# A change to a kernel

A Trainium2 kernel in raw Bass. Each change is traced through the code before it is run; then its result is given, and at the end why.

## The inputs

From the reference program:

~~~python
kernel_name = 'mk_gnn_ffn_d1_gnn_r32_57d9bd'
~~~

The reference program's inputs, by name, type and shape:

~~~text
x: float32 [3125, 256]
src: int32 [53125]
dst: int32 [53125]
edge_type_16: int32 [53125]
edge_weight1: float32 [53125, 1]
L0_gnn_weight: float32 [16, 256, 256]
L0_ffn_Wr: float32 [256, 8]
L0_ffn_br: float32 [8]
L0_ffn_W1: float32 [8, 256, 512]
L0_ffn_b1: float32 [8, 512]
L0_ffn_W2: float32 [8, 512, 256]
L0_ffn_b2: float32 [8, 256]
L0_ffn_gamma: float32 [256]
L0_ffn_beta: float32 [256]
~~~

## The kernel

This version passes the check below. Parts that the changes do not touch are left out, as marked.

~~~python
import numpy as np
import concourse.bass as bass
from concourse import mybir
from contextlib import ExitStack
F32 = mybir.dt.float32
F32R = mybir.dt.float32r
I32 = mybir.dt.int32
U32 = mybir.dt.uint32
ALU = mybir.AluOpType
ACT = mybir.ActivationFunctionType
AX = mybir.AxisListType
P = 128
N_NODES, D = 3125, 256
N_RELS = 16
N_EDGES = 53125
N_EXPERTS, D_FF, TOP_K = 8, 512, 2
LN_EPS = 1e-5
CAPACITY = float(-(-N_NODES * 5 // (4 * N_EXPERTS)))
KH = D // P
OFF = P // 2
NT = -(-(N_NODES + OFF) // P)
LAST = N_NODES + OFF - (NT - 1) * P
CHUNK = 512
NCH = -(-N_EDGES // CHUNK)
CT = CHUNK // P
TAIL = N_EDGES - (NCH - 1) * CHUNK
NO_NODE = 1 << 19
N_TILES = NCH * CT
GT = 3
NGR = -(-N_TILES // GT)
WINS = (11, 15, 17)
PLACE = (0, 5, 11)
# ... lines 33 to 35 left out
RN = 3 * P
RW = RN + GN
FRONT = 32
# ... lines 39 to 43 left out
def last_node(g):
    return min(PACE * g + drift(g) + GN - 1, N_NODES - 1 + GN)
# ... lines 46 to 67 stand in the diff
NF = D_FF // P
NQ = TOP_K * NF
NU = NQ // 2
ACOLS = NG * TG
KEYS = P * N_RELS
NEWTON = 11
assert NT % 2 == 1 and NG == 13
# ... lines 75 to 80 stand in the diff
        base = [16512]
        def region(nbytes):
            at = base[0]
            base[0] = at + -(-nbytes // 32) * 32
            assert base[0] <= nc.sbuf_usable_end, base[0]
            return at
        def at(name, shape, dtype, offset):
            return nc.alloc_sbuf_tensor_at(name, shape, dtype, offset=offset)
        def sb(name, shape, dtype=F32):
# ... lines 90 to 110 stand in the diff
        mean_sum = sb("mean_sum", [P, KH, NT])
        mean = sb("mean", [P, KH])
        rt = sb("rt", [1, 16, N_EXPERTS])
        warm = sb("warm", [1, 2])
# ... lines 115 to 122 left out
        stat2 = sb("stat2", [P, 2, 6])
        mv2 = sb("mv2", [P, 2, 2])
# ... lines 125 to 128 left out
        y2 = sb("y2", [P, 2])
# ... lines 130 to 144 left out
        fl_col = sb("fl_col", [P, 2])
        norm_flat = norm_col[:].rearrange("p c j -> p (c j)")
        idx_flat = idx_col[:].rearrange("p c j -> p (c j)")
# ... lines 148 to 155 stand in the diff
        src_rows = at("src_rows", [NCH, CHUNK], I32, r_rows)
        rel_rows = at("rel_rows", [NCH, CHUNK], I32, r_rows + 2048)
# ... lines 158 to 168 left out
        agg = ring[:, FRONT:FRONT + KH * N_RELS * RW].rearrange("p (h r n) -> p h r n", h=KH, r=N_RELS)
# ... lines 170 to 178 left out
        fb_agg = at("fb_agg", [P, KH, N_RELS, P], F32, r_agg)
# ... lines 180 to 185 left out
        fb_zero = at("fb_zero", [P, P], F32, r_agg + 47104)
        fb_idx = at("fb_idx", [P, CT], I32, r_agg + 47616)
        fb_stat = at("fb_stat", [P, 6], F32, r_agg + 47648)
# ... lines 189 to 194 stand in the diff
        lo = at("lo", [P, 2 * GT, D], F32R, r_edge + 18432)
        sel = at("sel", [P, 2, GT, WK], F32R, r_edge + 24576)
        w1_all = at("w1_all", [P, N_EXPERTS, KH, D_FF], F32, r_edge)
        z = at("z", [P, 2, 2, D], F32, r_edge)
        o = at("o", [P, 2, 2, D], F32, r_edge + 4096)
        ps = ctx.enter_context(nc.psum_tensor("ps", [P, 8, 512], F32))
        bank = [ps[:, i, :] for i in range(8)]
# ... lines 202 to 208 stand in the diff
        stat1_ready, mv1_ready, rstd1_ready, nb1_ready, xn_ready = (
            sem("stat1_ready"), sem("mv1_ready"), sem("rstd1_ready"), sem("nb1_ready"), sem("xn_ready"))
        xn_stored = sem("xn_stored")
        floats_ready, meta_tp, idx_ready_sem, meta_copied, dve_meta = (
            sem("floats_ready"), sem("meta_tp"), sem("idx_copied"), sem("meta_copied"), sem("dve_meta"))
        dst_ready, w0_ps, flag_cols, places_ready, keys_ready, flag_ready = (
# ... lines 215 to 218 left out
        summed, carried, evacuated, crossed = sem("summed"), sem("carried"), sem("evacuated"), sem("crossed")
        transformed = sem("transformed")
        x1_ready, stat2_ready, mv2_ready, root_ready, rec_ready, m_ready, y_ready = (
            sem("x1_ready"), sem("stat2_ready"), sem("mv2_ready"), sem("root_ready"), sem("rec_ready"),
            sem("m_ready"), sem("y_ready"))
        xl_ready, xl_tp, xlt_ready = sem("xl_ready"), sem("xl_tp"), sem("xlt_ready")
        fb_const, fb_step, fb_gathered = sem("fb_const"), sem("fb_step"), [sem(f"fb_gathered{k}") for k in range(CT)]
        fb_split_hi, fb_split_lo, fb_sel_ready, fb_summed = (
            sem("fb_split_hi"), sem("fb_split_lo"), sem("fb_sel_ready"), sem("fb_summed"))
        fb_evac, fb_transformed, fb_x, fb_ln, fb_xl, fb_tp, fb_xlt, fb_keys, fb_kept, fb_closed = (
            sem("fb_evac"), sem("fb_transformed"), sem("fb_x"), sem("fb_ln"), sem("fb_xl"), sem("fb_tp"),
            sem("fb_xlt"), sem("fb_keys"), sem("fb_kept"), sem("fb_closed"))
        mean_ready, logits_ready, route, exp_done = sem("mean_ready"), sem("logits_ready"), sem("route"), sem("exp_done")
        idx_ready = sem("idx_ready")
        w1_in_sem = sem("w1_in")
# ... lines 234 to 248 left out
        full = LAST // 16 * 16
        def tiles_of(g):
            return range(GT * g, min(GT * g + GT, N_TILES))
        def sums(g):
# ... lines 253 to 258 stand in the diff
        def flat(a):
            return a.rearrange("(c e) -> c e", e=CHUNK)
        def rows_in(t0, t1):
            return x_in[t0 * P - OFF:t1 * P - OFF, :].rearrange("(t p) d -> p t d", p=P)
        @block.sync
        def _(sp):
            for b, (t0, t1) in enumerate(XBLOCKS):
                if b == 0:
                    sp.dma_start(x[OFF:P, 0, :], x_in[0:P - OFF, :]).then_inc(x_in_sem[0], 16)
                first, end = max(t0, 1), min(t1, NT - 1)
# ... lines 269 to 271 left out
            sp.dma_start(x[full:LAST, NT - 1, :], x_in[N_NODES - LAST + full:N_NODES, :]).then_inc(x_in_sem[-1], 16)
            for b, (t0, t1) in enumerate(XBLOCKS):
                sp.wait_ge(xn_ready, t1)
                if b == 0:
# ... lines 276 to 298 stand in the diff
                sp.dma_start(w2_raw[:, k * NF:(k + 1) * NF, :], w2_in.rearrange("e (j p) d -> e p j d", p=P)[e]
                             ).then_inc(w2_got[k], 16)
                sp.dma_start(b2_pair[0:1, k, :], b2_in[bass.ds(e, 1), :]).then_inc(b2_got, 16)
            def store_out(gi, b):
                sp.wait_ge(o_ready, gi + 1)
                sp.dma_start(out[bass.ds(gi * TG - OFF, TG), :].rearrange("(s p) d -> p s d", p=P),
                             o[:, b, :, :]).then_inc(out_written[b], 16)
# ... lines 306 to 316 stand in the diff
            sp.dma_start(out[N_NODES - LAST + full:N_NODES, :], o[full:LAST, 0, 0, :]).then_inc(out_written[0], 16)
            sp.wait_ge(out_written[0], 16 * (NG // 2) + 48)
            sp.wait_ge(out_written[1], 16 * (NG // 2))
        @block.gpsimd
        def _(pool):
# ... lines 322 to 330 left out
            nc.gpsimd.memset(norm_rows[cut:NCH, :], 0.0).then_inc(rows_filled, 1)
# ... lines 332 to 337 stand in the diff
            nc.gpsimd.affine_select(out=ident[:], in_=ident[:], compare_op=ALU.not_equal, fill=1.0, base=0,
                                    pattern=[[-1, P]], channel_multiplier=1).then_inc(ident_ready, 1)
            nc.gpsimd.memset(ones[:], 1.0)
# ... lines 341 to 361 left out
            general = pool.value_load(flag[0:1, 0:1], min_val=0, max_val=1)
# ... lines 363 to 369 stand in the diff
                nc.gpsimd.tensor_copy(fb_iota[:], fb_int[:]).then_inc(fb_const, 1)
                with pool.Fori(0, NT) as t:
                    with pool.Fori(0, NCH) as c:
# ... lines 373 to 384 left out
                pool.wait_ge(fb_xlt, KH * NT + KH)
            def rstd_pool(var, out_ap, n, half, ready, step_at, count=1):
# ... lines 387 to 402 stand in the diff
            nc.gpsimd.tensor_copy(xs_hi[:, 0, :, :], acc[:, :, 0:TG]).then_inc(xshi_ready, 1)
            nc.gpsimd.tensor_copy(xs_hi[:, 1, :, :], acc[:, :, TG:2 * TG]).then_inc(xshi_ready, 1)
            for k in range(TOP_K):
                pool.wait_ge(w2hi_ready, k + 1)
                half = slice(k * NF, k * NF + NF)
                nc.gpsimd.tensor_tensor(w2_lo[:, half, :], w2_raw[:, half, :], w2_hi[:, half, :].bitcast(F32),
                                        ALU.subtract).then_inc(w2lo_ready, 1)
# ... lines 410 to 416 stand in the diff
                    pool.wait_ge(ffn1_done, gi * NU + NU)
# ... lines 418 to 426 stand in the diff
            step(2, 0)
            with pool.Fori(1, 5) as i:
# ... lines 429 to 433 left out
        def _(act):
# ... lines 435 to 441 stand in the diff
                nc.scalar.dma_start(rows[cut:end, :], flat(src[cut * CHUNK:end * CHUNK])).then_inc(here, 16)
                nc.scalar.dma_start(rows[end:NCH, 0:TAIL], src[end * CHUNK:N_EDGES].unsqueeze(0)).then_inc(here, 16)
# ... lines 444 to 476 left out
            def evacuate(gr):
                n = GN_LAST if gr == NGR - 1 else GN
                window = sums(gr)[:, :, 0:n * N_RELS].rearrange("p h (n r) -> p h r n", r=N_RELS)
# ... lines 480 to 490 stand in the diff
                                     ).then_inc(root_ready, 1)
            def keep(t):
                act.wait_ge(xl_tp, t + 1)
                for h in range(KH):
                    nc.scalar.activation(acc[:, h, t * P:(t + 1) * P], bank[6][:, h * P:(h + 1) * P], ACT.Copy,
                                         accum_out=mean_sum[:, h, t:t + 1]).then_inc(xlt_ready, 1)
            for gr in range(NGR):
# ... lines 498 to 500 left out
                for t in range(NT):
                    if gr == DONE_AT[t] + 3:
# ... lines 503 to 508 stand in the diff
                for t in range(NT):
# ... lines 510 to 523 stand in the diff
                with act.Fori(0, NT) as t:
                    with act.Fori(0, NCH) as c:
                        for k in range(CT):
# ... lines 527 to 529 left out
                            nc.scalar.activation(fb_hi[:], fb_gath[:, k, :], ACT.Copy,
                                                 scale=norm_col[:, bass.ds(c, 1), k]).then_inc(fb_split_hi, 1)
                    act.wait_ge(fb_closed, t + 1)
                    for b in range(8):
                        cols = slice(b % 4 * 32, b % 4 * 32 + 32)
# ... lines 535 to 543 stand in the diff
                                             accum_out=mean_sum[:, h, bass.ds(t, 1)]).then_inc(fb_xlt, 1)
            act.wait_ge(route, 2)
            nc.scalar.activation(rt[:, 2, :], rt[:, 0, :], ACT.Exp, bias=rt[:, 1, 0:1], accum_out=rt[:, 3, 0:1]
# ... lines 547 to 594 left out
        def _(dve):
# ... lines 596 to 732 left out
            def carry(gr):
                at0 = dve.value_load(place0[0:1, gr:gr + 1], min_val=0, max_val=RN - 1)
                dve.wait_ge(summed, gr + 1)
                dve.wait_ge(evacuated, gr)
# ... lines 737 to 753 stand in the diff
                V.bn_aggr(mv2[:, t % 2, :], stat2[:, t % 2, :]).then_inc(mv2_ready, 1)
# ... lines 755 to 764 left out
            def refined(t):
                b = slice(t % 2, t % 2 + 1)
                dve.wait_ge(m_ready, t + 1)
                V.scalar_tensor_tensor(out=y2[:, b], in0=m2[:, b], scalar=1.5, in1=rec2[:, b], op0=ALU.add,
                                       op1=ALU.mult).then_inc(y_ready, 1)
# ... lines 770 to 776 stand in the diff
                choose(gr)
# ... lines 778 to 796 left out
                for t in range(NT):
                    if gr == DONE_AT[t] + 2:
                        add_messages(t)
                    if gr == DONE_AT[t] + 3:
# ... lines 801 to 806 stand in the diff
                    if gr == DONE_AT[t] + 3:
# ... lines 808 to 814 stand in the diff
                if DONE_AT[t] + 3 >= NGR:
# ... lines 816 to 818 left out
                    refine(t)
# ... lines 820 to 825 stand in the diff
                    n[0] += 1
# ... lines 827 to 834 left out
                assert n[0] == NEWTON
            dve.wait_ge(flag_ready, 1)
# ... lines 837 to 844 stand in the diff
                    with dve.Fori(0, NCH) as c:
                        for k in range(CT):
# ... lines 847 to 851 left out
                            V.scalar_tensor_tensor(out=fb_lo[:], in0=fb_gath[:, k, :], scalar=norm_col[:, bass.ds(c, 1), k],
                                                   in1=fb_hi[:].bitcast(F32), op0=ALU.mult, op1=ALU.subtract
                                                   ).then_inc(fb_split_lo, 1)
# ... lines 855 to 861 stand in the diff
                    nop_waits(dve)
                    V.bn_stats(fb_stat[:], tile).then_inc(fb_ln, 1)
                    dve.wait_ge(fb_ln, t * (NEWTON + 3) + 2)
# ... lines 865 to 871 stand in the diff
                dve.wait_ge(fb_xlt, KH * NT + KH)
# ... lines 873 to 929 left out
            def residual(gi, b, n):
                if not isinstance(gi, int) or gi >= 2:
                    dve.wait_ge(o_ready, gi - 1)
                dve.wait_ge(xlb_ready, gi + 1)
# ... lines 934 to 940 stand in the diff
                    V.bn_stats(stat[:, s, :], z[:, b, s, :]).then_inc(stat3_ready, 1)
                dve.wait_ge(stat3_ready, gi * 2 + n)
                nop_waits(dve)
                for s in range(n):
                    last = V.bn_aggr(mv3[:, b, s, :], stat[:, s, :])
                last.then_inc(mv3_ready, 1)
            def norm_out(gi, b, n):
                dve.wait_ge(rstd3_ready, gi + 1)
                dve.wait_ge(xb_ready, gi + 1)
                for s in range(n):
                    V.scalar_tensor_tensor(out=z[:, b, s, :], in0=z[:, b, s, :], scalar=mv3[:, b, s, 0:1],
                                           in1=gamma[:], op0=ALU.subtract, op1=ALU.mult).then_inc(zg_ready, 1)
                if not isinstance(gi, int) or gi >= 2:
                    dve.wait_ge(out_written[b], gi * 8 - 8 if b else gi * 8 + 16)
                for s in range(n):
# ... lines 956 to 962 stand in the diff
            for u in range(NU):
                gelu_lo(0, 0, u)
            dve.wait_ge(b2_ps, 1)
            V.tensor_copy(b2c[:], bank[6][:, 0:D]).then_inc(b2_ready, 1)
# ... lines 967 to 988 left out
        def _(pe):
# ... lines 990 to 992 left out
            def split_product(out_ap, a_hi, a_lo, b_hi, b_lo, first, last):
                mm(out_ap, a_lo, b_hi, start=first, stop=False)
                mm(out_ap, a_hi, b_lo, start=False, stop=False)
                return mm(out_ap, a_hi, b_hi, start=False, stop=last)
# ... lines 997 to 1016 left out
            def sum_group(gr):
# ... lines 1018 to 1021 left out
                for i, j in enumerate(tiles):
                    pe.wait_ge(lo_ready, j + 1)
                    first, last = i == 0, i == len(tiles) - 1
                    n = WINS[i] * N_RELS
                    cols = slice(PLACE[i] * N_RELS, PLACE[i] * N_RELS + n)
                    for part in (hi, lo):
                        for h in range(KH):
                            done = mm(sums(gr)[:, h, cols], part[:, j % (2 * GT), h * P:(h + 1) * P],
# ... lines 1030 to 1065 stand in the diff
                if gr == 2:
# ... lines 1067 to 1077 stand in the diff
            with pe.If(general):
                pe.wait_ge(fb_const, 2)
                pe.wait_ge(xlt_ready, KH * NT + KH)
                with pe.Fori(0, NT) as t:
# ... lines 1082 to 1084 left out
                    with pe.Fori(0, NCH) as c:
                        for k in range(CT):
# ... lines 1087 to 1089 left out
                            for part in (fb_hi, fb_lo):
                                for b in range(8):
                                    h = b // 4
                                    last = mm(bank[b], part[:, h * P:(h + 1) * P], fb_sel[:, b % 4 * 512:b % 4 * 512 + 512],
                                              start=False, stop=False)
                            last.then_inc(fb_summed, 1)
                    for b in range(8):
# ... lines 1097 to 1105 stand in the diff
                        last = nc.tensor.transpose(bank[1][:, h * P:(h + 1) * P],
                                                   fb_row[:, h * P:(h + 1) * P], ident[:])
                    last.then_inc(fb_tp, 1)
            pe.wait_ge(mean_ready, 1)
            pe.wait_ge(b1t_ready, 1)
            for h in range(KH):
                last = mm(bank[5][0:1, 0:N_EXPERTS], mean[:, h:h + 1], wr[:, h, :], start=h == 0, stop=h == KH - 1)
# ... lines 1113 to 1115 left out
            def ffn1(gi, b):
                pe.wait_ge(xslo_ready, gi + 1)
                for u in range(NU):
# ... lines 1119 to 1121 left out
                    for v in range(2):
                        k, f = divmod(2 * u + v, NF)
                        for kh in range(KH):
                            cols = slice(f * P, (f + 1) * P)
# ... lines 1126 to 1157 left out
def build(nc, shapes):
    args = [nc.dram_tensor(f"in_{n}_dram", s, d, kind="ExternalInput").ap() for n, (s, d) in shapes.items()]
    args.append(nc.dram_tensor("out_0_dram", (N_NODES, D), F32, kind="ExternalOutput").ap())
# ... lines 1161 to 1169 left out
~~~

## The check

Each version is built for the chip and then run in the instruction-level simulator with its race detector on. The run must end, and the outputs must be finite and agree with the reference within bounds. A version can fail by a data race, a semaphore race, a deadlock, NaN or inf, wrong values, a read of memory that it has not written, or a refusal by the build. The simulator fills memory that was never written with NaN and refuses most reads of bytes that still belong to an earlier tile.

## Change 1, to the kernel above

~~~diff
--- before.py
+++ after.py
@@ -46,22 +46,25 @@
 GROUPS_FOR = [min([g for g in range(1, NGR) if first_node(g) + OFF >= P * (t + 1)] + [NGR]) for t in range(NT)]
 TILES_BEFORE = [max(0, int(last_node(g) + OFF - RN) // P + 1) if last_node(g) + OFF >= RN else 0 for g in range(NGR)]
 CROSSES = [int(PACE * g + drift(g) + GN + OFF) // RN > int(max(0, first_node(g)) + OFF) // RN for g in range(NGR)]
-UNITS = N_RELS * KH
-PER_GROUP = 6
+CHUNKS = ((0, 3), (3, 6), (6, 9), (9, 12), (12, 16))
+NC = len(CHUNKS)
+MOST = max(b - a for a, b in CHUNKS)
+N_CHUNKS = NT * NC
 def plan():
     at, out = 0, []
     for g in range(NGR):
-        start = at
-        while at < NT * UNITS and at - start < PER_GROUP and GROUPS_FOR[at // UNITS] < g + (at < UNITS):
-            at += 1
-        out.append((start, at))
-    out.append((at, NT * UNITS))
-    return out
-PLAN = plan()
+        ready = at < N_CHUNKS and GROUPS_FOR[at // NC] < g
+        out.append(at if ready else None)
+        at += ready
+    return out, at
+CHUNK_WITH, N_INSIDE = plan()
+LAST_CHUNKS = N_CHUNKS - NC
+AHEAD = 2
+assert LAST_CHUNKS - 2 <= N_INSIDE <= LAST_CHUNKS
 FIRST_CHECK = 20
 CHECK_TILE = next(t for t in range(NT) if GROUPS_FOR[t] > FIRST_CHECK + 12)
-DONE_AT = [next(g for g in range(NGR + 1) if PLAN[g][1] >= (t + 1) * UNITS) for t in range(NT)]
-assert all(TILES_BEFORE[g] == 0 or DONE_AT[TILES_BEFORE[g] - 1] <= g for g in range(NGR))
+DONE_AT = [CHUNK_WITH.index(t * NC + NC - 1) if t * NC + NC <= N_INSIDE else NGR for t in range(NT)]
+assert all(TILES_BEFORE[g] == 0 or DONE_AT[TILES_BEFORE[g] - 1] <= g + 1 for g in range(NGR))
 XBLOCKS = ((0, 3), (3, 8), (8, 14), (14, 19), (19, 23), (23, NT))
 TG = 2 * P
 NG = -(-NT * P // TG)
@@ -75,6 +78,8 @@
 def gnn_ffn(nc, x_in, src_in, dst_in, rel_in, norm_in, w_in, wr_in, br_in, w1_in, b1_in, w2_in, b2_in,
             gamma_in, beta_in, out):
     xn_d = nc.dram_tensor("xn_d", [NT * P - OFF, D], F32, kind="Internal").ap()
+    x1_d = nc.dram_tensor("x1_d", [NT * P, D], F32, kind="Internal").ap()
+    xl_d = nc.dram_tensor("xl_d", [NT * P, D], F32, kind="Internal").ap()
     xn_tiles = xn_d[P - OFF:, :].rearrange("(t p) d -> p t d", p=P)
     ctx = ExitStack()
     with ctx:
@@ -90,21 +95,20 @@
             return at(name, shape, dtype, region(4 * int(np.prod(shape[1:]))))
         def sem(name):
             return ctx.enter_context(nc.semaphore(name))
-        x = sb("x", [P, NT, D])
-        acc = sb("acc", [P, KH, ACOLS])
-        r_xl = region(4 * 2 * NG * D)
-        xl = at("xl", [P, 2 * NG, D], F32, r_xl)
-        r_check = r_xl + 4 * 16 * D
+        r_acc = region(4 * KH * ACOLS)
+        acc = at("acc", [P, KH, ACOLS], F32, r_acc)
+        r_check = r_acc + 4 * 12 * P
         w0 = at("w0", [P, NGR], F32, r_check)
         b1_rows = at("b1_rows", [N_EXPERTS * NF, P], F32, r_check + 576)
         fl = at("fl", [P, 2, N_TILES], F32, r_check + 1088)
-        fl_row = at("fl_row", [1, 8, NGR + 1], F32, r_check + 4416)
+        fl_row = at("fl_row", [1, 8, NGR + 1], F32, r_check + 4 * ACOLS)
+        assert 1088 + 4 * 2 * N_TILES <= 4 * 13 * P - 4 * P and 4 * 8 * (NGR + 1) <= 4 * 13 * P - 4 * P
+        xt = sb("xt", [P, 3, D])
+        xl = sb("xl", [P, 2, D])
         ident = sb("ident", [P, P])
         ones = sb("ones", [P, P])
         minus_half = sb("minus_half", [P, 6])
         eps = sb("eps", [P, 6])
-        gamma = sb("gamma", [P, D])
-        beta = sb("beta", [P, D])
         wr = sb("wr", [P, KH, N_EXPERTS])
         b1t = sb("b1t", [P, N_EXPERTS * NF])
         b1s = sb("b1s", [P, NQ])
@@ -148,8 +152,18 @@
         key_flat = key_col[:].rearrange("p c j -> p (c j)")
         r_w = region(32768)
         w = at("w", [P, N_RELS, KH, D], F32, r_w)
+        w_lo = at("w_lo", [P, N_RELS, KH, D], F32R, r_w)
         g_hi = at("g_hi", [P, 2, NQ, TG], F32R, r_w)
         g_lo = at("g_lo", [P, 2, NQ, TG], F32R, r_w + 16384)
+        r_whi = region(32768)
+        x = at("x", [P, NT, D], F32, r_whi)
+        w_hi = at("w_hi", [P, N_RELS, KH, D], F32R, r_whi)
+        gamma = at("gamma", [P, D], F32, r_whi)
+        beta = at("beta", [P, D], F32, r_whi + 1024)
+        x1_g = at("x1_g", [P, 2, 2, D], F32, r_whi + 2048)
+        xl_g = at("xl_g", [P, 2, 2, D], F32, r_whi + 6144)
+        sum_hi = sb("sum_hi", [P, 2, KH, MOST, P], F32R)
+        sum_lo = sb("sum_lo", [P, 2, KH, MOST, P], F32R)
         r_agg = region(53248)
         xn = at("xn", [P, NT, D], F32, r_agg)
         r_rows = r_agg + 4 * NT * D
@@ -189,6 +203,7 @@
         fb_mv = at("fb_mv", [P, 2], F32, r_agg + 47680)
         fb_row = at("fb_row", [P, D], F32, r_agg + 48128)
         fb_root = at("fb_root", [P, 3], F32, r_agg + 47712)
+        fb_xt = at("fb_xt", [P, D], F32, r_agg + 49152)
         r_edge = region(32768)
         gath = at("gath", [P, 4 * GT, D], F32, r_edge)
         hi = at("hi", [P, 2 * GT, D], F32R, r_edge + 12288)
@@ -202,7 +217,16 @@
         win_flat = bank[7][:, 0:N_TILES]
         x_in_sem = [sem(f"x_in{b}") for b in range(len(XBLOCKS))]
         src_here, dst_here, rel_here, norm_here = sem("src_here"), sem("dst_here"), sem("rel_here"), sem("norm_here")
-        consts_in, bc_in, w_here = sem("consts_in"), sem("bc_in"), sem("w_here")
+        consts_in, bc_in = sem("consts_in"), sem("bc_in")
+        w_here = [sem(f"w_here{c}") for c in range(NC)]
+        whi_ready, wlo_ready = sem("whi_ready"), sem("wlo_ready")
+        sumhi_ready, sumlo_ready, chunk_done = sem("sumhi_ready"), sem("sumlo_ready"), sem("chunk_done")
+        xt_here = [sem(f"xt_here{b}") for b in range(3)]
+        x1_stored = [sem(f"x1_stored{b}") for b in range(3)]
+        xl_stored = [sem(f"xl_stored{b}") for b in range(2)]
+        xt_zeroed = sem("xt_zeroed")
+        group_in = [sem("group_in0"), sem("group_in1")]
+        fb_loaded, fb_stored = sem("fb_loaded"), sem("fb_stored")
         x_zeroed, rows_filled, ident_ready = sem("x_zeroed"), sem("rows_filled"), sem("ident_ready")
         ring_zeroed = sem("ring_zeroed")
         pool_step, consts_ready = sem("pool_step"), sem("consts_ready")
@@ -253,6 +277,8 @@
             return ps[:, 2 * (g % 2):2 * (g % 2) + 2, :]
         def rows_of(t):
             return LAST if t == NT - 1 else P
+        def xt_of(t):
+            return 2 if t == NT - 1 else t % 2
         block = ctx.enter_context(nc.Block())
         def nop_waits(engine):
             engine.nop(nofuse=True)
@@ -276,23 +302,68 @@
                     sp.dma_start(xn_d[0:P - OFF, :], xn[OFF:P, 0, :]).then_inc(xn_stored, 16)
                 first = max(t0, 1)
                 sp.dma_start(xn_tiles[:, first - 1:t1 - 1, :], xn[:, first:t1, :]).then_inc(xn_stored, 16)
-            for r in range(N_RELS):
-                sp.dma_start(w[:, r, :, :], w_in[r].rearrange("(h p) o -> p h o", p=P)).then_inc(w_here, 16)
+            for c, (r0, r1) in enumerate(CHUNKS):
+                sp.dma_start(w[:, r0:r1, :, :], w_in[r0:r1].rearrange("r (h p) o -> p r h o", p=P)
+                             ).then_inc(w_here[c], 16)
             sp.dma_start(b1_rows[:], b1_in.rearrange("e (j p) -> (e j) p", p=P)).then_inc(consts_in, 16)
             sp.dma_start(wr[:], wr_in.rearrange("(h p) e -> p h e", p=P)).then_inc(consts_in, 16)
             sp.dma_start(br[:], br_in.unsqueeze(0)).then_inc(consts_in, 16)
-            sp.dma_start(gamma[:], gamma_in.unsqueeze(0).to_broadcast([P, D])).then_inc(bc_in, 16)
-            sp.dma_start(beta[:], beta_in.unsqueeze(0).to_broadcast([P, D])).then_inc(bc_in, 16)
-            sp.wait_ge(summed, NGR)
-            for e in range(N_EXPERTS):
-                sp.dma_start(w1_all[:, e, :, :], w1_in[e].rearrange("(h p) f -> p h f", p=P)).then_inc(w1_in_sem, 16)
+            sp.wait_ge(xt_zeroed, 2)
+            sp.dma_start(xt[OFF:P, 0, :], x_in[0:P - OFF, :]).then_inc(xt_here[0], 16)
+            sp.dma_start(xt[:, 1, :], x_in[P - OFF:2 * P - OFF, :]).then_inc(xt_here[1], 16)
+            sp.dma_start(xt[0:full, 2, :], x_in[N_NODES - LAST:N_NODES - LAST + full, :]).then_inc(xt_here[2], 16)
+            sp.dma_start(xt[full:LAST, 2, :], x_in[N_NODES - LAST + full:N_NODES, :]).then_inc(xt_here[2], 16)
+            def load_w1():
+                sp.wait_ge(summed, NGR)
+                for e in range(N_EXPERTS):
+                    sp.dma_start(w1_all[:, e, :, :], w1_in[e].rearrange("(h p) f -> p h f", p=P)).then_inc(w1_in_sem, 16)
+            late = next(t for t in range(NT) if DONE_AT[t] + 4 >= NGR)
+            for t in range(NT):
+                b = xt_of(t)
+                sp.wait_ge(x1_ready, t + 1)
+                sp.dma_start(x1_d[t * P:(t + 1) * P, :], xt[:, b, :]).then_inc(x1_stored[b], 16)
+                if t == late:
+                    load_w1()
+                sp.wait_ge(xl_ready, t + 1)
+                sp.dma_start(xl_d[t * P:(t + 1) * P, :], xl[:, t % 2, :]).then_inc(xl_stored[t % 2], 16)
+                if t + 2 < NT - 1:
+                    sp.wait_ge(x1_stored[b], 16 * (t // 2) + 16)
+                    sp.dma_start(xt[:, b, :], x_in[(t + 2) * P - OFF:(t + 3) * P - OFF, :]).then_inc(xt_here[b], 16)
+            sp.wait_ge(x1_stored[0], 16 * (NT // 2))
+            sp.wait_ge(x1_stored[1], 16 * (NT // 2))
+            sp.wait_ge(x1_stored[2], 16)
+            sp.wait_ge(xl_stored[0], 16 * (NT // 2) + 16)
+            sp.wait_ge(xl_stored[1], 16 * (NT // 2))
             sp.wait_ge(flag_ready, 1)
             general = sp.value_load(flag[0:1, 0:1], min_val=0, max_val=1)
             with sp.If(general):
-                sp.wait_ge(xl_ready, NT)
-                sp.dma_start(x[OFF:P, 0, :], x_in[0:P - OFF, :]).then_inc(fb_x, 16)
-                sp.dma_start(x[:, 1:NT - 1, :], rows_in(1, NT - 1)).then_inc(fb_x, 16)
-                sp.dma_start(x[0:LAST, NT - 1, :], x_in[N_NODES - LAST:N_NODES, :]).then_inc(fb_x, 16)
+                sp.wait_ge(transformed, NT)
+                sp.wait_ge(fb_const, 1)
+                for t in range(NT):
+                    r0, r1 = (OFF if t == 0 else 0), rows_of(t)
+                    first = t * P - OFF + r0
+                    sp.dma_start(fb_xt[r0:r1, :], x_in[first:first + r1 - r0, :]).then_inc(fb_loaded, 16)
+                    sp.wait_ge(fb_loaded, 16 * t + 16)
+                    sp.dma_start(x1_d[t * P:t * P + r1, :], fb_xt[0:r1, :]).then_inc(fb_stored, 16)
+                    sp.wait_ge(fb_stored, 16 * t + 16)
+                with sp.Fori(0, NT) as t:
+                    sp.wait_ge(fb_stored, t * 32 + 16 * NT)
+                    sp.dma_start(fb_xt[:], x1_d[bass.ds(t * P, P), :]).then_inc(fb_x, 16)
+                    sp.wait_ge(fb_xl, t + 1)
+                    sp.dma_start(x1_d[bass.ds(t * P, P), :], fb_xt[:]).then_inc(fb_stored, 16)
+                    sp.dma_start(xl_d[bass.ds(t * P, P), :], fb_row[:]).then_inc(fb_stored, 16)
+                sp.wait_ge(fb_stored, 48 * NT)
+                sp.wait_ge(fb_xlt, KH * NT + KH)
+            def load_group(gi, b, n):
+                rows = bass.ds(gi * TG, n * P)
+                for tile, rows_d in ((xl_g, xl_d), (x1_g, x1_d)):
+                    sp.dma_start(tile[:, b, 0:n, :], rows_d[rows, :].rearrange("(s p) d -> p s d", p=P)
+                                 ).then_inc(group_in[b], 16)
+            sp.wait_ge(transformed, NT)
+            load_group(0, 0, 2)
+            sp.dma_start(gamma[:], gamma_in.unsqueeze(0).to_broadcast([P, D])).then_inc(bc_in, 16)
+            sp.dma_start(beta[:], beta_in.unsqueeze(0).to_broadcast([P, D])).then_inc(bc_in, 16)
+            load_group(1, 1, 2)
             sp.wait_ge(idx_ready, 1)
             for k in range(TOP_K):
                 e = sp.value_load(top_i[0:1, k:k + 1], min_val=0, max_val=N_EXPERTS - 1)
@@ -306,11 +377,15 @@
             sp.wait_ge(o_ready, 1)
             sp.dma_start(out[0:P - OFF, :], o[OFF:P, 0, 0, :]).then_inc(out_written[0], 16)
             sp.dma_start(out[P - OFF:TG - OFF, :], o[:, 0, 1, :]).then_inc(out_written[0], 16)
+            load_group(2, 0, 2)
             store_out(1, 1)
+            load_group(3, 1, 2)
             with sp.Fori(1, NG // 2 - 1) as i:
                 for b in range(2):
                     store_out(2 * i + b, b)
+                    load_group(2 * i + b + 2, b, 2)
             store_out(NG - 3, 0)
+            load_group(NG - 1, 0, 1)
             store_out(NG - 2, 1)
             sp.wait_ge(o_ready, NG)
             sp.dma_start(out[N_NODES - LAST:N_NODES - LAST + full, :], o[0:full, 0, 0, :]).then_inc(out_written[0], 16)
@@ -332,6 +407,8 @@
             pool.wait_ge(rows_filled, 4)
             nc.gpsimd.memset(x[0:OFF, 0, :], 0.0).then_inc(x_zeroed, 1)
             nc.gpsimd.memset(x[:, NT - 1, :], 0.0).then_inc(x_zeroed, 1)
+            nc.gpsimd.memset(xt[0:OFF, 0, :], 0.0).then_inc(xt_zeroed, 1)
+            nc.gpsimd.memset(xt[:, 2, :], 0.0).then_inc(xt_zeroed, 1)
             nc.gpsimd.memset(eps[:], LN_EPS)
             nc.gpsimd.memset(minus_half[:], -0.5)
             after(nc.gpsimd.memset(ident[:], 0.0))
@@ -363,7 +440,7 @@
             with pool.If(general):
                 pool.wait_ge(transformed, NT)
                 pool.wait_ge(xl_ready, NT)
-                nc.gpsimd.memset(x[0:OFF, 0, :], 0.0).then_inc(x_zeroed, 1)
+                nc.gpsimd.memset(fb_xt[0:OFF, :], 0.0)
                 nc.gpsimd.memset(fb_zero[:], 0.0)
                 nc.gpsimd.iota(fb_int[:], [[1, KEYS]], base=0, channel_multiplier=0).then_inc(fb_const, 1)
                 pool.wait_ge(fb_const, 1)
@@ -387,16 +464,17 @@
                 nc.gpsimd.tensor_tensor(var_eps[:, 0:n], var, eps[:, 0:n], ALU.add).then_inc(pool_step, 1)
                 pool.wait_ge(pool_step, step_at)
                 nc.gpsimd.tensor_tensor(out_ap, var_eps[:, 0:n], half, ALU.pow).then_inc(ready, count)
-            def add_b2(gi, n):
-                cols = xl[:, bass.ds(gi * 2, n), :]
+            def add_b2(gi, b, n):
+                pool.wait_ge(group_in[b], gi * 16 + 16 if b else gi * 16 + 32)
+                cols = xl_g[:, b, 0:n, :]
                 nc.gpsimd.tensor_tensor(cols, cols, b2c[:].unsqueeze(1).to_broadcast([P, n, D]), ALU.add
                                         ).then_inc(xlb_ready, 1)
             def rstd_out(gi, b, n, step_at):
                 pool.wait_ge(mv3_ready, gi + 1)
                 rstd_pool(mv3[:, b, 0:n, 1], rstd3[:, bass.ds(gi * 2, n)], n, minus_half[:, 0:n],
                           rstd3_ready, step_at)
-            def add_beta(gi, n):
-                cols = x[:, bass.ds(gi * 2, n), :]
+            def add_beta(gi, b, n):
+                cols = x1_g[:, b, 0:n, :]
                 nc.gpsimd.tensor_tensor(cols, cols, beta[:].unsqueeze(1).to_broadcast([P, n, D]), ALU.add
                                         ).then_inc(xb_ready, 1)
             pool.wait_ge(xlt_ready, KH * NT + KH)
@@ -410,7 +488,7 @@
             pool.wait_ge(b2_ready, 1)
             pool.wait_ge(bc_in, 32)
             pool.wait_ge(xl_ready, NT)
-            add_b2(0, 2)
+            add_b2(0, 0, 2)
             base_steps = steps[0]
             def step(gi, b):
                 if not isinstance(gi, int) or gi + 2 < NG:
@@ -418,9 +496,9 @@
                     nc.gpsimd.tensor_copy(xs_hi[:, b, :, :], acc[:, :, bass.ds(gi * TG + 2 * TG, TG)]
                                           ).then_inc(xshi_ready, 1)
                 if not isinstance(gi, int) or gi + 1 < NG:
-                    add_b2(gi + 1, 1 if isinstance(gi, int) and gi + 1 == NG - 1 else 2)
+                    add_b2(gi + 1, 1 - b, 1 if isinstance(gi, int) and gi + 1 == NG - 1 else 2)
                 n = 1 if isinstance(gi, int) and gi == NG - 1 else 2
-                add_beta(gi, n)
+                add_beta(gi, b, n)
                 rstd_out(gi, b, n, gi + (base_steps + 1))
             step(0, 0)
             step(1, 1)
@@ -435,7 +513,6 @@
             act.sem_inc(gelu_done, NU)
             act.sem_inc(xlt_ready, KH)
             act.sem_inc(fb_xlt, KH)
-            act.sem_inc(fb_kept, 1)
             cut, end = NCH // 32 * 32, NCH - 1
             def load_rows(rows, src, here):
                 nc.scalar.dma_start(rows[0:cut, :], flat(src[0:cut * CHUNK])).then_inc(here, 16)
@@ -480,11 +557,27 @@
                 at0 = act.value_load(place0[0:1, gr:gr + 1], min_val=0, max_val=RN - 1)
                 act.wait_ge(carried if gr else summed, max(gr, 1))
                 if TILES_BEFORE[gr]:
-                    act.wait_ge(transformed, TILES_BEFORE[gr])
+                    act.wait_ge(sumlo_ready, NC * TILES_BEFORE[gr])
                 if CROSSES[gr]:
                     at1 = act.value_load(place1[0:1, gr:gr + 1], min_val=FRONT - GN, max_val=FRONT - 1)
                     nc.scalar.activation(agg_before[:, :, :, bass.ds(at1, n)], window, ACT.Copy).then_inc(crossed, 1)
                 nc.scalar.activation(agg[:, :, :, bass.ds(at0, n)], window, ACT.Copy).then_inc(evacuated, 1)
+            def weights_hi(c):
+                r0, r1 = CHUNKS[c]
+                act.wait_ge(w_here[c], 16)
+                nc.scalar.activation(w_hi[:, r0:r1, :, :], w[:, r0:r1, :, :], ACT.Copy).then_inc(whi_ready, 1)
+            def sums_hi(i):
+                t, c = divmod(i, NC)
+                r0, r1 = CHUNKS[c]
+                if i >= 2:
+                    act.wait_ge(chunk_done, i - 1)
+                if c == 0:
+                    act.wait_ge(evacuated, GROUPS_FOR[t])
+                if i == 0:
+                    act.wait_ge(ring_zeroed, 1)
+                col, n = t * P % RN, rows_of(t)
+                nc.scalar.activation(sum_hi[:, i % 2, :, 0:r1 - r0, 0:n], agg[:, :, r0:r1, col:col + n], ACT.Copy
+                                     ).then_inc(sumhi_ready, 1)
             def root(t):
                 act.wait_ge(mv2_ready, t + 1)
                 nc.scalar.activation(root2[:, t % 2:t % 2 + 1], mv2[:, t % 2, 1:2], ACT.Sqrt, bias=eps[:, 0:1]
@@ -503,6 +596,10 @@
                         root(t)
                 if gr > 1:
                     evacuate(gr - 2)
+                if 1 <= gr <= NC:
+                    weights_hi(gr - 1)
+                if CHUNK_WITH[gr] is not None:
+                    sums_hi(CHUNK_WITH[gr])
                 if gr == 3:
                     act.wait_ge(b1_tp, 1)
                     nc.scalar.activation(b1t[:], bank[6][:, 0:N_EXPERTS * NF], ACT.Copy).then_inc(b1t_ready, 1)
@@ -510,14 +607,20 @@
                     if gr == DONE_AT[t] + 6:
                         keep(t)
             evacuate(NGR - 2)
+            for i in range(N_INSIDE, LAST_CHUNKS):
+                sums_hi(i)
             evacuate(NGR - 1)
-            for t in range(NT):
-                if DONE_AT[t] + 3 >= NGR:
-                    root(t)
-                if t == NT - 1:
-                    nc.scalar.activation(warm[:, 0:1], ident[0:1, 0:1], ACT.Exp)
-                if DONE_AT[t] + 6 >= NGR:
-                    keep(t)
+            for c in range(NC):
+                sums_hi(LAST_CHUNKS + c)
+                for t in range(NT - 1):
+                    if c == AHEAD - 1 and DONE_AT[t] + 3 >= NGR:
+                        root(t)
+                    if c == NC - 2 and t < NT - 2 and DONE_AT[t] + 6 >= NGR:
+                        keep(t)
+            keep(NT - 2)
+            root(NT - 1)
+            nc.scalar.activation(warm[:, 0:1], ident[0:1, 0:1], ACT.Exp)
+            keep(NT - 1)
             act.wait_ge(flag_ready, 1)
             general = act.value_load(flag[0:1, 0:1], min_val=0, max_val=1)
             with act.If(general):
@@ -535,9 +638,6 @@
                         last = nc.scalar.activation(fb_agg[:, b // 4, :, cols],
                                                     bank[b].rearrange("p (n r) -> p r n", r=N_RELS), ACT.Copy)
                     last.then_inc(fb_evac, 1)
-                    act.wait_ge(fb_xl, t + 1)
-                    nc.scalar.activation(xl[:, bass.ds(t, 1), :].rearrange("p a d -> p (a d)"), fb_row[:], ACT.Copy
-                                         ).then_inc(fb_kept, 1)
                     act.wait_ge(fb_tp, t + 1)
                     for h in range(KH):
                         nc.scalar.activation(acc[:, h, bass.ds(t * P, P)], bank[1][:, h * P:(h + 1) * P], ACT.Copy,
@@ -737,17 +837,31 @@
                 node = sums(gr)[:, :, 0:N_RELS]
                 V.tensor_tensor(node, node, agg[:, :, :, bass.ds(at0, 1)].rearrange("p h r n -> p h (r n)"), ALU.add
                                 ).then_inc(carried, 1)
+            def weights_lo(c):
+                r0, r1 = CHUNKS[c]
+                dve.wait_ge(whi_ready, c + 1)
+                V.tensor_tensor(w_lo[:, r0:r1, :, :], w[:, r0:r1, :, :], w_hi[:, r0:r1, :, :].bitcast(F32), ALU.subtract
+                                ).then_inc(wlo_ready, 1)
+            def sums_lo(i):
+                t, c = divmod(i, NC)
+                r0, r1 = CHUNKS[c]
+                dve.wait_ge(sumhi_ready, i + 1)
+                col, n = t * P % RN, rows_of(t)
+                V.tensor_tensor(sum_lo[:, i % 2, :, 0:r1 - r0, 0:n], agg[:, :, r0:r1, col:col + n],
+                                sum_hi[:, i % 2, :, 0:r1 - r0, 0:n].bitcast(F32), ALU.subtract).then_inc(sumlo_ready, 1)
             def add_messages(t):
                 dve.wait_ge(transformed, t + 1)
                 n = rows_of(t)
                 if t == CHECK_TILE:
                     V.tensor_scalar(flag[:, 0:1], bank[4 + t % 2][0:1, 384:385], 0.5, None, ALU.is_gt
                                     ).then_inc(flag_ready, 1)
-                V.tensor_tensor(x[0:n, t, :], x[0:n, t, :], bank[4 + t % 2][0:n, 0:D], ALU.add).then_inc(x1_ready, 1)
+                b = xt_of(t)
+                dve.wait_ge(xt_here[b], 32 if t == NT - 1 else 16 * (t // 2) + 16)
+                V.tensor_tensor(xt[0:n, b, :], xt[0:n, b, :], bank[4 + t % 2][0:n, 0:D], ALU.add).then_inc(x1_ready, 1)
             def spread(t):
                 dve.wait_ge(x1_ready, t + 1)
                 nop_waits(dve)
-                V.bn_stats(stat2[:, t % 2, :], x[:, t, :]).then_inc(stat2_ready, 1)
+                V.bn_stats(stat2[:, t % 2, :], xt[:, xt_of(t), :]).then_inc(stat2_ready, 1)
             def moments(t):
                 dve.wait_ge(stat2_ready, t + 1)
                 nop_waits(dve)
@@ -770,7 +884,10 @@
             def normalise(t):
                 b = slice(t % 2, t % 2 + 1)
                 dve.wait_ge(y_ready, t + 1)
-                V.tensor_scalar(xl[:, t, :], x[:, t, :], mv2[:, t % 2, 0:1], y2[:, b], ALU.subtract, ALU.mult
+                if t >= 2:
+                    dve.wait_ge(xl_stored[t % 2], 16 * (t // 2))
+                    dve.wait_ge(xl_tp, t - 1)
+                V.tensor_scalar(xl[:, t % 2, :], xt[:, xt_of(t), :], mv2[:, t % 2, 0:1], y2[:, b], ALU.subtract, ALU.mult
                                 ).then_inc(xl_ready, 1)
             dve.wait_ge(consts_ready, 1)
             for gr in range(NGR):
@@ -801,6 +918,10 @@
                         invert(t)
                 if gr > 1:
                     carry(gr - 1)
+                if 1 <= gr <= NC:
+                    weights_lo(gr - 1)
+                if CHUNK_WITH[gr] is not None:
+                    sums_lo(CHUNK_WITH[gr])
                 for t in range(NT):
                     if gr == DONE_AT[t] + 2:
                         spread(t)
@@ -808,7 +929,9 @@
                         refine(t)
                 misses(gr - FIRST_CHECK)
             carry(NGR - 1)
-            for t in range(NT):
+            for i in range(N_INSIDE, LAST_CHUNKS):
+                sums_lo(i)
+            def finish(t):
                 if DONE_AT[t] + 2 >= NGR:
                     add_messages(t)
                     spread(t)
@@ -820,6 +943,12 @@
                 if DONE_AT[t] + 4 >= NGR:
                     refined(t)
                     normalise(t)
+            for c in range(NC):
+                sums_lo(LAST_CHUNKS + c)
+                if c == AHEAD - 1:
+                    for t in range(NT - 1):
+                        finish(t)
+            finish(NT - 1)
             def reciprocal_root(t, var, ve, y, m):
                 n = [0]
                 def then(ins):
@@ -837,8 +966,6 @@
             general = dve.value_load(flag[0:1, 0:1], min_val=0, max_val=1)
             with dve.If(general):
                 dve.wait_ge(fb_const, 2)
-                dve.wait_ge(fb_x, 48)
-                dve.wait_ge(x_zeroed, 3)
                 V.tensor_scalar(key_flat, key_flat, float(OFF * N_RELS), None, ALU.add).then_inc(fb_keys, 1)
                 dve.wait_ge(fb_keys, 1)
                 with dve.Fori(0, NT) as t:
@@ -855,7 +982,8 @@
                     dve.wait_ge(fb_sel_ready, (t + 1) * N_TILES)
                     V.tensor_scalar(key_flat, key_flat, float(-KEYS), None, ALU.add).then_inc(fb_keys, 1)
                     dve.wait_ge(fb_keys, t + 2)
-                    tile = x[:, bass.ds(t, 1), :].rearrange("p a d -> p (a d)")
+                    tile = fb_xt[:]
+                    dve.wait_ge(fb_x, t * 16 + 16)
                     dve.wait_ge(fb_transformed, t + 1)
                     V.tensor_tensor(tile, tile, bank[0][:, 0:D], ALU.add).then_inc(fb_ln, 1)
                     dve.wait_ge(fb_ln, t * (NEWTON + 3) + 1)
@@ -865,7 +993,7 @@
                     nop_waits(dve)
                     V.bn_aggr(fb_mv[:], fb_stat[:]).then_inc(fb_ln, 1)
                     dve.wait_ge(fb_ln, t * (NEWTON + 3) + 3)
-                    dve.wait_ge(fb_kept, t + 1)
+                    dve.wait_ge(fb_xlt, t * KH + KH)
                     y = fb_root[:, 1:2]
                     reciprocal_root(t, fb_mv[:, 1:2], fb_root[:, 0:1], y, fb_root[:, 2:3])
                     V.tensor_scalar(fb_row[:], tile, fb_mv[:, 0:1], y, ALU.subtract, ALU.mult).then_inc(fb_xl, 1)
@@ -934,7 +1062,7 @@
                 for s in range(n):
                     dve.wait_ge(ffn2_done, gi * 2 + (s + 1 + 2))
                     V.tensor_tensor(z[:, b, s, :], bank[4 + s][:, 0:D],
-                                    xl[:, bass.ds(gi * 2 + s, 1), :].rearrange("p a d -> p (a d)"), ALU.add
+                                    xl_g[:, b, s, :], ALU.add
                                     ).then_inc(z_ready, 1)
                 for s in range(n):
                     dve.wait_ge(z_ready, gi * 2 + (s + 1 + 2))
@@ -956,7 +1084,7 @@
                     dve.wait_ge(zg_ready, gi * 2 + (s + 1))
                     last = V.scalar_tensor_tensor(out=o[:, b, s, :], in0=z[:, b, s, :],
                                                   scalar=rstd3[:, bass.ds(gi * 2 + s, 1)],
-                                                  in1=x[:, bass.ds(gi * 2 + s, 1), :].rearrange("p a d -> p (a d)"),
+                                                  in1=x1_g[:, b, s, :],
                                                   op0=ALU.mult, op1=ALU.add)
                 last.then_inc(o_ready, 1)
             dve.wait_ge(bc_in, 32)
@@ -1030,36 +1158,38 @@
                                       sel[:, gr % 2, i, 0:n], start=first and part is hi, stop=last and part is lo,
                                       skip_group_check=True)
                 done.then_inc(summed, 1)
-            def transform(units):
-                for u in range(*units):
-                    t, k = divmod(u, UNITS)
-                    if k == 0:
-                        pe.wait_ge(evacuated, GROUPS_FOR[t])
-                        if t >= 2:
-                            pe.wait_ge(x1_ready, t - 1)
-                    if t == CHECK_TILE and k == 0:
-                        pe.wait_ge(flag_cols, 2)
-                        mm(bank[4 + t % 2][0:1, 384:385], fl_col[:, 0:1], ones[:, 0:1], start=True, stop=False)
-                        mm(bank[4 + t % 2][0:1, 384:385], fl_col[0:1, 1:2], ones[0:1, 0:1], start=False, stop=True)
-                    if t == 0 and k == 0:
-                        pe.wait_ge(w_here, 16 * N_RELS)
-                        pe.wait_ge(ring_zeroed, 1)
-                    r, h = divmod(k, KH)
-                    col = t * P % RN
-                    n = rows_of(t)
-                    done = mm(bank[4 + t % 2][0:n, 0:D], agg[:, h, r, col:col + n], w[:, r, h, :], start=k == 0,
-                              stop=k == UNITS - 1)
-                    if k == UNITS - 1:
-                        done.then_inc(transformed, 1)
+            def transform(i):
+                t, c = divmod(i, NC)
+                r0, r1 = CHUNKS[c]
+                b, n = 4 + t % 2, rows_of(t)
+                if c == 0 and t >= 2:
+                    pe.wait_ge(x1_ready, t - 1)
+                if c == 0 and t == CHECK_TILE:
+                    pe.wait_ge(flag_cols, 2)
+                    mm(bank[b][0:1, 384:385], fl_col[:, 0:1], ones[:, 0:1], start=True, stop=False)
+                    mm(bank[b][0:1, 384:385], fl_col[0:1, 1:2], ones[0:1, 0:1], start=False, stop=True)
+                if t == 0:
+                    pe.wait_ge(wlo_ready, c + 1)
+                pe.wait_ge(sumlo_ready, i + 1)
+                for r in range(r0, r1):
+                    for h in range(KH):
+                        done = split_product(bank[b][0:n, 0:D], sum_hi[:, i % 2, h, r - r0, 0:n],
+                                             sum_lo[:, i % 2, h, r - r0, 0:n], w_hi[:, r, h, :], w_lo[:, r, h, :],
+                                             r == 0 and h == 0, r == N_RELS - 1 and h == KH - 1)
+                done.then_inc(chunk_done, 1)
+                if c == NC - 1:
+                    pe.wait_ge(chunk_done, i + 1)
+                    pe.sem_inc(transformed, 1)
             def xl_tile(t):
                 pe.wait_ge(xl_ready, t + 1)
                 pe.wait_ge(xlt_ready, t * KH + KH)
                 for h in range(KH):
-                    last = nc.tensor.transpose(bank[6][:, h * P:(h + 1) * P], xl[:, t, h * P:(h + 1) * P], ident[:])
+                    last = nc.tensor.transpose(bank[6][:, h * P:(h + 1) * P], xl[:, t % 2, h * P:(h + 1) * P], ident[:])
                 last.then_inc(xl_tp, 1)
             for gr in range(NGR):
                 sum_group(gr)
-                transform(PLAN[gr])
+                if CHUNK_WITH[gr] is not None:
+                    transform(CHUNK_WITH[gr])
                 for t in range(NT):
                     if gr == DONE_AT[t] + 4:
                         xl_tile(t)
@@ -1067,11 +1197,14 @@
                     pe.wait_ge(consts_in, 48)
                     nc.tensor.transpose(bank[6][:, 0:N_EXPERTS * NF], b1_rows[:],
                                         ident[0:N_EXPERTS * NF, 0:N_EXPERTS * NF]).then_inc(b1_tp, 1)
-            for t in range(NT):
-                if DONE_AT[t] == NGR:
-                    transform((max(PLAN[NGR][0], t * UNITS), (t + 1) * UNITS))
-                if t > 0 and DONE_AT[t - 1] + 4 >= NGR:
-                    xl_tile(t - 1)
+            for i in range(N_INSIDE, LAST_CHUNKS):
+                transform(i)
+            for c in range(NC):
+                transform(LAST_CHUNKS + c)
+                for t in range(NT - 2):
+                    if c == AHEAD - 1 and DONE_AT[t] + 4 >= NGR:
+                        xl_tile(t)
+            xl_tile(NT - 2)
             xl_tile(NT - 1)
             pe.wait_ge(flag_ready, 1)
             general = pe.value_load(flag[0:1, 0:1], min_val=0, max_val=1)
@@ -1097,9 +1230,12 @@
                         last = mm(bank[b], fb_zero[:], fb_iota[:, 0:512], start=False, stop=True)
                     last.then_inc(fb_closed, 1)
                     pe.wait_ge(fb_evac, t + 1)
-                    for u in range(UNITS):
-                        r, h = divmod(u, KH)
-                        last = mm(bank[0][:, 0:D], fb_agg[:, h, r, :], w[:, r, h, :], start=u == 0, stop=u == UNITS - 1)
+                    for r in range(N_RELS):
+                        for h in range(KH):
+                            for part in (w_lo, w_hi):
+                                last = mm(bank[0][:, 0:D], fb_agg[:, h, r, :], part[:, r, h, :].bitcast(F32),
+                                          start=r == 0 and h == 0 and part is w_lo,
+                                          stop=r == N_RELS - 1 and h == KH - 1 and part is w_hi)
                     last.then_inc(fb_transformed, 1)
                     pe.wait_ge(fb_xl, t + 1)
                     for h in range(KH):
~~~

### Trace

1. Hunks in the diff's order.
 - The plan becomes 5 chunks of relations per tile, at most one chunk per group.
 - `x1_d` and `xl_d` are added in DRAM.
 - `x` moves under `w_hi`, the check buffers move under `acc`, and `xt` (3 slots) and `xl` (2 slots) become small rings.
 - `w_lo`, `w_hi`, `sum_hi`, `sum_lo`, `x1_g`, `xl_g` and `fb_xt` appear.
 - New semaphores are declared.
 - SP gains streaming loads and stores, fallback copies and `load_group`.
 - Pool gains `xt` memsets and the `group_in` waits.
 - ACT and DVE gain `weights_*` and `sums_*`; their tails are reordered.
 - `normalise`, `residual` and `norm_out` read the new buffers.
 - PE's `transform` becomes a split product.

2. Constants: NT = 25, LAST = 117, full = 112, NG = 13, N_TILES = 416, NGR = 139, N_CHUNKS = 125, LAST_CHUNKS = 120, MOST = 4.

3. Space. `x` 25600 becomes `r_whi` 32768 (+7168). `xl` 26624 goes, `xt` 3072 and `xl` 2048 come (-21504). `gamma`, `beta` go (-2048). `sum_hi`, `sum_lo` add 16384. The net is 0 bytes. `fb_xt` ends at 50176 of 53248.

4. Check buffers under `acc`. `r_check` is tile 12 of half 0: `fl` ends at 6144+4416 = 10560, below tile 25 at 12800. `fl_row` starts at 19456, tile 12 of half 1, and ends at 23936, below 26112. Does `keep(12)` overwrite them too early? It runs near group 82; CHECK_TILE is about tile 6 and consumes `fl_col` near group 34. `b1_rows` is read at `gr == 2`. `w0` was already overwritten by old `xl` tile 16 near group 100, so it cannot serve every group. Its readers are left out; the printed checks end well before.

5. `w_hi` over `x`. `weights_hi(c)` waits `w_here[c]`; SP loads `w` only after `sp.wait_ge(xn_ready, t1)` reaches 25, so `x` has been consumed. `weights_lo` subtracts in place elementwise after `whi_ready`, and PE waits `wlo_ready, c + 1`. Closed.

6. Sum slots. `sums_hi(i)` waits `chunk_done, i - 1`, so chunk i-2, the last user of slot i%2, is complete. `sums_lo` follows through `sumhi_ready, i + 1`, and PE through `sumlo_ready, i + 1`. For i = 0 ACT waits `ring_zeroed`. For tile 24 n = 117 in the writers and in PE alike, so no unwritten columns are read.

7. Ring overwrite. `evacuate(g)` waits `sumlo_ready, NC * TILES_BEFORE[g]`. Can ACT wait on itself? `evacuate(g)` stands in iteration g+2, and the assertion puts the last needed chunk in iteration at most g+1, so `sums_hi` is already issued. DVE reaches the matching `sums_lo` after `carry(g)`, which needs `evacuated` g only, i.e. `evacuate(g-1)`. In iteration gr, `sums_hi` requires at most gr-1 evacuations, and `evacuate(gr-2)` has just provided them. No cycle.

8. PSUM. Only the first product has `start`, and bank 4+t%2 is reused after `x1_ready, t - 1`. The Trainium skill's page on PSUM says a first matmul clears bits over the bank and written quadrants, not data, so the flag at column 384 survives. `transformed` is raised after `pe.wait_ge(chunk_done, i + 1)`, so the sequencer increment follows real completion.

9. `xt` ring. Slots 0 and 1 take 12 tiles each, slot 2 only tile 24. At t = 0 SP stores slot 0, waits `xl_ready` 1 and `x1_stored[0]` 16, then loads tile 2; DVE for tile 2 waits 32. At t = 21 tile 23 is loaded; DVE waits 16*11+16 = 192. Tile 24 waits 32 for two loads. The zero rows are ordered by `xt_zeroed` 2 before SP's loads. The closing waits 192, 192, 16, 208, 192 match 12, 12, 1, 13, 12 stores.

10. `xl` ring. `normalise(t)` waits `xl_stored[t % 2], 16 * (t // 2)` and `xl_tp, t - 1`: tile t-2 is both stored and transposed. For t = 24 these are 192 and 23, which the earlier tiles reach.

11. Tail deadlock. At c = 1 DVE runs `sums_lo(121)`, then `finish` up to tile 23. ACT runs `sums_hi(121)`, then `root(23)`. PE runs `transform(121)`. Does `xl_tile(22)` wait on a late `keep`? N_INSIDE is at least 118, so tile 22's last chunk, 114, is at group 135 or before, and tile 21's at 130 or before; `keep(21)` at 136 is inside the loop. `finish(23)` needs `xl_tp` 22, from `xl_tile(21)`, also in the loop. At c = 3 `sums_hi(123)` needs `chunk_done` 122, given by `transform(121)`, so a late `keep(22)` is reachable. After that, `xl_tile(23)`, `keep(23)`, `root(24)`, `finish(24)` and `xl_tile(24)` follow in a line.

12. SP in the tail. `late` is at least 22; its `load_w1` waits `summed` 139. After that DVE's `add_messages` needs `xt` of tile late+1 at most, here tile 24, and that load was issued before SP's loop over the tiles. No cycle.

13. Group loads. `load_group(0)` follows `transformed` 25, so `w_hi` is free; the fallback adds `fb_xlt`. Each load adds 32: gi = 0 waits 32, gi = 1 waits 32, gi = 2 waits 64, gi = 12 waits 224 = 7*32. `load_group(gi+2)` follows `o_ready, gi + 1`, after `norm_out(gi)` read `x1_g`. `Fori(1, 5)` loads 4 to 11, then 12 with one tile, rows 3072 to 3200. `beta` and `gamma` are waited through `bc_in` 32.

14. Loop of waits: `add_b2(gi+1)` needs `norm_out(gi-1)`, whose beta and rstd are in `step(gi-1)`, earlier on Pool. It closes.

15. Fallback: 16*25 first stores, then 32 per tile; DVE overwrites `fb_row` only after `fb_x` for the tile, issued after both previous stores. `fb_xt[0:OFF]` is zeroed before the `fb_const` increment on which SP waits.

16. Legality: new ACT and DVE operands are SBUF, three free dimensions, same start partition. Pool touches no PSUM. A float32r stationary operand of 117 columns is new; the Trainium skill does not forbid it, and its PSUM page mentions such a matmul with 70 columns. Semaphores grow by about two dozen; the exact total is partly hidden.

17. Weighing: the riskiest new access is ACT's `evacuate` over ring columns that the sums read, closed by the `sumlo_ready` wait; next is the tail ordering, closed in step 11. The remaining doubt lies in hidden readers of the check buffers and the semaphore count. The forecast is a pass.

Verdict before the run: it passes the check (chance of passing: 82 in 100).

### Result

The version passed the check. It also gave the right result on a Trainium2 chip.

## Why change 1 passed

A near version failed with a data race:

~~~text
RaceCondition: Single-core race (core 0)
READ(ring_120) without proper synchronization with prior op WRITE(ring_120) which is Activation instruction #798, but this READ is only synchronized with Activation instructions through #792.
Prior Instruction I-6571 : ACT Activation out=[dt.float32@ring_120_set:R[Activation_tmp_6569][[13216, 128], [412, 32], [1, 28]]] in=[dt.float32@ps_set+1024:[[4096, 128], [512, 2], [1, 16], [16, 28]], 0, 1, 0] func=ActivationFunctionType.Copy  update:S[evacuated]++1
[cut]
~~~

From that version to this one (the hunks that bear on the fault; 5 others are left out):

~~~diff
--- before.py
+++ after.py
@@ -569,4 +572,6 @@
                 if i >= 2:
                     act.wait_ge(chunk_done, i - 1)
+                if c == 0:
+                    act.wait_ge(evacuated, GROUPS_FOR[t])
                 if i == 0:
                     act.wait_ge(ring_zeroed, 1)
~~~

The easiest place to break was ACT reading its own recent writes. `evacuate` copies a PSUM window into `agg`, and a few instructions later `sums_hi` reads columns of the same ring on the same queue. The version holds because of `act.wait_ge(evacuated, GROUPS_FOR[t])` under `if c == 0:`; later chunks of the tile follow it on the queue. The plan issues a chunk inside the loop only when `GROUPS_FOR[at // NC] < g`, so the wait is met by at most gr-1 evacuations, which `evacuate(gr - 2)` completes.

The near version lacked that wait. Its message names an Activation writing 32 rows of 28 columns at pitch 412 (RW = 384 + 28) into the ring with `update:S[evacuated]++1`, as #798, while the read is synchronized only through #792. The reader is cut; it is likely the `sums_hi` copy, since `sums_lo` first waits `sumhi_ready`, raised later on ACT. The five other differing hunks are not printed.

The rule comes from the message and the added wait, and agrees with the Trainium skill's VectorE page: a same-engine read after write, here ACT's, needs a wait or an explicit drain. That page also measured a stale read of a ScalarE accumulator output. What the near version would do on a chip was not run.

The trace in hindsight. The forecast was right, but no step closed the decisive risk. Step 7 met the `evacuated` wait only as a possible deadlock, and its count of gr-1 is correct. Step 17 ranked "ACT's `evacuate` over ring columns that the sums read" as riskiest: that is overwriting after the read, closed by `sumlo_ready`, whereas the near version failed on reading after the write.

Step 16 goes further than the page's words in "mentions such a matmul with 70 columns": the PSUM page names M=70 and, in brackets, float32r matmuls, and does not plainly say that those had 70 columns.

The totals in steps 2 to 4 and the counts in steps 9, 10 and 13 recount correctly. Step 4 rested on unprinted `w0` readers, and step 16 on a partly hidden semaphore count; the pass settles both for the checked run: the build accepted the semaphores, and the simulator reported no fault from the `w0` readers. The printed result does not say whether step 15's fallback ran.

To carry over. When a change makes an engine read a buffer that the same engine wrote shortly before, look for a wait that covers the last write needed, or an explicit drain between the two, besides checking that the buffer is not overwritten too early.
